# A change to a kernel

A Trainium2 kernel in raw Bass. Each change is traced through the code before it is run; then its result is given, and at the end why.

## The inputs

From the reference program:

~~~python
kernel_name = 'mk_adaln_ffn_d1_seqx_r4_5d9366'
~~~

The reference program's inputs, by name, type and shape:

~~~text
x: float32 [8, 256, 256]
cond_256: float32 [8, 64]
L0_cond_q_right: float32 [4, 64]
L0_cond_spectral_gate: float32 [1, 1, 1, 64]
L0_ffn_router_w: float32 [256, 8]
L0_ffn_router_b: float32 [8]
L0_ffn_w1: float32 [8, 256, 2048]
L0_ffn_b1: float32 [8, 2048]
L0_ffn_w2: float32 [8, 1024, 256]
L0_ffn_b2: float32 [8, 256]
~~~

## The kernel

This version passes the check below. Parts that the changes do not touch are left out, as marked.

~~~python
import concourse.bass as bass
from concourse import mybir
from contextlib import ExitStack
def adaln_moe_ffn_kernel(nc, x, cond, q_right, gate, router_w, router_b, w1, b1, w2, b2, out):
    F32 = mybir.dt.float32
    F32R = mybir.dt.float32r
    BF16 = mybir.dt.bfloat16
    F16 = mybir.dt.float16
    I32 = mybir.dt.int32
    ALU = mybir.AluOpType
    ACT = mybir.ActivationFunctionType
    AX = mybir.AxisListType
    P = 128
    BATCH, SEQ, DIM = x.shape
    TOK = BATCH * SEQ
    NB = TOK // P
    NE = router_w.shape[1]
    HID = w2.shape[1]
    QC = 4
    COLS = 32
    GROUPS = P // COLS
    QD = DIM // QC
    KH = DIM // P
    JH = QD // KH
    NC = HID // P
    ITEM = 512
    NSUB = ITEM // P
    SIZES = (256, 288, 320, 352, 384, 512)
    BLOCKS = [(size + P - 1) // P for size in SIZES]
    SPARE = TOK // ITEM - 1
    TAB = NE + SPARE
    UNIT = 1024
    W1U = KH * 2 * HID // UNIT
    W2U = HID // P * DIM // UNIT
    CPU1 = NC // W1U
    RING = 3
    CARRIED = NC + 1 - RING
    YB = 3
    BANK = (0, 1, 1, 0)
    PLACE = (0, 0, 1, 1)
    SIG_RING = 4
    BIG = 4096
    EPS = 1e-8
    x_flat = x.rearrange("b s d -> (b s) d")
    out_flat = out.rearrange("b s d -> (b s) d")
    x_rows = nc.dram_tensor("x_rows", (TOK, DIM), F32, kind="Internal").ap()
    ctx = ExitStack()
    with ctx:
        def sb(name, cols, dt=F32, rows=P):
            return ctx.enter_context(nc.sbuf_tensor(name, [rows, cols], dt))
        def ps(name):
            return ctx.enter_context(nc.psum_tensor(name, [P, 512], F32))
        def sem(name):
            return ctx.enter_context(nc.semaphore(name))
# ... lines 55 to 62 left out
        x_rot = x_tok
        sig = arena[:, 0:SIG_RING * ITEM].rearrange("p (c t) -> p c t", c=SIG_RING)
        u32 = arena[:, SIG_RING * ITEM:8 * ITEM].rearrange("p (c t) -> p c t", c=8 - SIG_RING)
        x_t = sb("x_t", NB * DIM)[:, :].rearrange("p (k t) -> p k t", k=KH)
# ... lines 67 to 71 left out
        work = sb("work", NB * P)
        logits_t = sb("logits_t", ITEM)
        y_out = [sb(f"y_out{b}", NSUB * DIM) for b in range(YB)]
        b1_t = sb("b1_t", P)
# ... lines 76 to 79 left out
        ident = sb("ident", P)
        iota = sb("iota", P)
        lower = sb("lower", P, BF16)
        ones16 = sb("ones16", P, BF16)
        ones = sb("ones", P)
# ... lines 85 to 88 left out
        spare_at = sb("spare_at", NE)
# ... lines 90 to 92 left out
        def early(rows, cols):
            taken[0] += cols
            return b2_all[0:rows, taken[0] - cols:taken[0]]
        q_rows = sb("q_rows", QD, rows=13)
        b1_rows = early(P, P)
# ... lines 98 to 110 left out
        iota16 = sb("iota16", P, BF16)
        wr = sb("wr", KH * NE)
        wr_rot = sb("wr_rot", KH * COLS)
        rb_rows = sb("rb_rows", 1)
        still = sb("still", ITEM, BF16)
        mx = sb("mx", NB)
        rank = sb("rank", NB, I32)
        in_row = sb("in_row", NE, BF16)
        e_steps = sb("e_steps", NB)
        oh = sb("oh", NB * NE, BF16)
        sm = sb("sm", 8 * NE)
        slot_q = sb("slot_q", NB, I32)
        slot_r = sb("slot_r", NB, I32)
        q16 = sb("q16", NB, BF16)
        r_f = sb("r_f", NB)
        idx_f = sb("idx_f", TAB * NSUB)
        def part(a, at, cols):
            return a[:, at:at + cols]
        TS = TAB * NSUB
        eq, cum, pos, ahead = (part(work, a * NB * NE, NB * NE) for a in range(4))
        slot_oh = part(work, 4 * NB * NE, NB * P // 2).bitcast(F16).rearrange("p (n r) -> p n r", n=NB)
        q_oh = sb("q_oh", NB * TS, F16)
        ct = sb("ct", NE * 8)
        pair = [[ps(f"{ag}{b}_ps") for ag in "ag"] for b in range(RING)]
        y_ps = [ps(f"y{h}_ps") for h in range(2)]
        xk_ps = pair[RING - 1]
        turn_ps = pair[0] + pair[1]
        early_ps, late_ps = y_ps
        consts_ready = sem("consts_ready")
        pool_chain = sem("pool_chain")
        dve_chain = sem("dve_chain")
        q_loaded = sem("q_loaded")
        wr_loaded = sem("wr_loaded")
        rb_loaded = sem("rb_loaded")
        b1_loaded = sem("b1_loaded")
# ... lines 146 to 158 left out
        b1_turned = sem("b1_turned")
        b1_t_done = sem("b1_t_done")
        x_turned = sem("x_turned")
        x_t_done = sem("x_t_done")
        x_t_done_v = sem("x_t_done_v")
        logits_t_ready = sem("logits_t_ready")
        logits_t_done = sem("logits_t_done")
        logits_ready = sem("logits_ready")
        in_row_ready = sem("in_row_ready")
        q_oh_ready = sem("q_oh_ready")
        ranks_ready = sem("ranks_ready")
        slots_ready = sem("slots_ready")
        idx_summed = sem("idx_summed")
        idx_ready = sem("idx_ready")
        s_idx_ready = sem("s_idx_ready")
        ctrl_ready = sem("ctrl_ready")
        rot_x_ready = sem("rot_x_ready")
        x_rot_done = sem("x_rot_done")
        x_rows_written = sem("x_rows_written")
# ... lines 178 to 181 left out
        gathered = [sem(f"gathered{s}") for s in range(NSUB)]
# ... lines 183 to 201 left out
        def f_size(w):
            return w & 7
        def f_expert(w):
            return (w >> 4) & (NE - 1)
        def load_last(eng):
            return eng.value_load(ctrl[0:1, 0:1], min_val=NE - 1, max_val=TAB - 1)
        def if_blocks(eng, word, body):
            with eng.If(f_size(word) < BLOCKS.index(3)):
                body(2)
            with eng.Else():
                with eng.If(f_size(word) < BLOCKS.index(4)):
                    body(3)
                with eng.Else():
                    body(4)
        def word_register(eng, name):
            return eng.alloc_register(name)
        def load_word(eng, register, i):
            eng.reg_load(register, ctrl[0:1, 1 + i:2 + i])
        def this_word(eng, register):
            return eng.snap(register, min_val=0, max_val=127)
        def spare_expert(eng, i):
            return f_expert(eng.value_load(ctrl[0:1, 1 + i:2 + i], min_val=0, max_val=127))
        def wrapped(c, i):
            return i + (2 if c >= CARRIED else 1)
        @block.sync
        def _(sp):
            sp.dma_start(q_rows[0:8, :], cond).then_inc(q_loaded, 16)
            sp.dma_start(q_rows[12:13, :], gate.rearrange("a b c j -> (a b c) j")).then_inc(q_loaded, 16)
            xv = x_flat.rearrange("(p n) d -> p n d", p=P)
            for g in range(4):
                sp.dma_start(x_tok[:, 4 * g:4 * g + 4, :], xv[:, 4 * g:4 * g + 4, :]).then_inc(x_loaded[g], 16)
            def load_w1(e, u):
                dst = w1_raw[:, u * UNIT:(u + 1) * UNIT].rearrange("p (b f) -> p b f", b=2 * KH)
                sp.dma_start(dst, w1_v[e, :, :, u * 256:(u + 1) * 256]).then_inc(w1_loaded[u], 16)
            def load_w2(e, h):
                dst = w2_raw[:, h * UNIT:(h + 1) * UNIT].rearrange("p (c d) -> p c d", d=DIM)
                sp.dma_start(dst, w2_v[e, h]).then_inc(w2_loaded[h], 16)
            def load_tile(i, e):
                for u in range(W1U):
                    sp.wait_ge(w1_split[u], i)
                    load_w1(e, u)
                for h in range(W2U):
                    sp.wait_ge(w2_split, i)
                    load_w2(e, h)
            for u in range(W1U):
                load_w1(0, u)
            for h in range(W2U):
                load_w2(0, h)
            for s in range(NSUB):
                sp.wait_ge(gathered[s], 16)
            sp.dma_start(b2_all[:, :], b2.rearrange("e d -> (e d)").partition_broadcast(P)).then_inc(b2_loaded, 16)
            for e in range(1, NE):
                load_tile(e, e)
            sp.wait_ge(ctrl_ready, 1)
            last_tile = load_last(sp)
            for i in range(NE, TAB):
                with sp.If(last_tile >= i):
                    load_tile(i, spare_expert(sp, i))
        @block.gpsimd
        def _(pool):
# ... lines 262 to 281 left out
            nc.gpsimd.iota(iota16[:, :], pattern=[[1, P]], base=0, channel_multiplier=0,
                           allow_small_or_imprecise_dtypes=True).then_inc(consts_ready, 1)
            nc.gpsimd.iota(tok_1[:, :], pattern=[[1, NB]], base=1, channel_multiplier=NB,
                           allow_small_or_imprecise_dtypes=True).then_inc(consts_ready, 1)
            nc.gpsimd.affine_select(out=lower[:, :], in_=ones16[:, :], compare_op=ALU.is_ge, fill=0.0,
                                    base=-1, pattern=[[1, P]], channel_multiplier=-1).then_inc(consts_ready, 1)
            nc.gpsimd.iota(spare_at[:, :], pattern=[[-ITEM, NE]], base=(NE - 1) * ITEM, channel_multiplier=0,
                           allow_small_or_imprecise_dtypes=True).then_inc(consts_ready, 1)
            for m, size in enumerate(SIZES[:-1]):
                last = nc.gpsimd.memset(sizes[:, m:m + 1], float(size))
            last.then_inc(consts_ready, 1)
            row_bound = pool.to_reg(TOK - 1)
            def gather(i):
                for s in range(NSUB):
                    nc.gpsimd.indirect_dma_start(
                        out=xg[:, s * DIM:(s + 1) * DIM], out_offset=None, in_=x_rows,
                        in_offset=bass.IndirectOffsetOnAxis(ap=g_idx[:, i * NSUB + s:i * NSUB + s + 1], axis=0),
                        bounds_check=row_bound, oob_is_err=False).then_inc(gathered[s], 16)
            def wait_gathered(i):
                for s in range(2, NSUB):
                    pool.wait_ge(gathered[s], (i + 1) * 16)
            def fetch(i):
                for s in range(NSUB):
                    nc.gpsimd.indirect_dma_start(
                        out=y_out[i % YB][:, s * DIM:(s + 1) * DIM], out_offset=None, in_=x_flat,
                        in_offset=bass.IndirectOffsetOnAxis(ap=g_idx[:, i * NSUB + s:i * NSUB + s + 1], axis=0),
                        bounds_check=row_bound, oob_is_err=False).then_inc(x_fetched[i % YB], 16)
            pool.wait_ge(x_rows_written, 4 * 16)
            pool.wait_ge(idx_ready, 1)
            def scatter_block(i, s):
                nc.gpsimd.indirect_dma_start(
                    out=out_flat,
                    out_offset=bass.IndirectOffsetOnAxis(ap=s_idx[:, i * NSUB + s:i * NSUB + s + 1], axis=0),
                    in_=y_out[i % YB][:, s * DIM:(s + 1) * DIM], in_offset=None,
                    bounds_check=row_bound, oob_is_err=False).then_inc(scattered[i % YB], 16)
            def scatter(i):
                for s in (0, 3, 1, 2):
                    if PLACE[s] == 0:
                        pool.wait_ge(y_done[BANK[s]], i + 2)
                    scatter_block(i, s)
            def wait_scattered(i):
                pool.wait_ge(scattered[i % YB], (i // YB + 1) * NSUB * 16)
# ... lines 324 to 345 left out
            def end_blocks(blocks):
                pool.wait_ge(last_added, 1)
                for s in range(1, min(blocks, 3)):
                    scatter_block(NE - 1, s)
                pool.wait_ge(last_added, 2)
                scatter_block(NE - 1, 0)
                if blocks == NSUB:
                    pool.wait_ge(last_added, 3)
                    scatter_block(NE - 1, 3)
                for i in range(NE - YB, NE - 1):
                    wait_scattered(i)
                pool.wait_ge(scattered[(NE - 1) % YB], ((NE - 1) // YB * NSUB + blocks) * 16)
# ... lines 358 to 369 left out
        @block.scalar
        def _(act):
            act.dma_start(q_rows[8:12, :], q_right).then_inc(q_loaded, 16)
            act.dma_start(wr[:, :], router_w.rearrange("(m k) e -> m (k e)", k=KH)).then_inc(wr_loaded, 16)
            act.wait_ge(pool_chain, 1)
            for g in range(GROUPS):
                act.dma_start(rb_rows[g * COLS:g * COLS + NE, :], router_b.rearrange("(e o) -> e o", o=1))\
                    .then_inc(rb_loaded, 16)
            act.dma_start(b1_rows[:, :], b1.rearrange("e (c f) -> (e c) f", f=P)).then_inc(b1_loaded, 16)
            for f in (0, 1, 2, 3, 4, 6):
                if f == 0:
                    act.wait_ge(sums_ready, 1)
                    nc.scalar.activation(nrm[:, 4:8], nrm[:, 0:4], ACT.Sqrt).then_inc(roots_ready, 1)
                act.wait_ge(x_turned, f + 1)
                nc.scalar.activation(x_t[:, f % 2, (f // 2) * 512:(f // 2 + 1) * 512], turn_ps[f % 4][:, :], ACT.Copy)\
                    .then_inc(x_t_done, 1)
            def w1_hi_part(i, u):
                act.wait_ge(w1_loaded[u], (i + 1) * 16)
                if i > 0:
                    act.wait_ge(a_done, (i - 1) * NC + CPU1 * (u + 1))
                nc.scalar.activation(w1_hi[:, u * UNIT:(u + 1) * UNIT], w1_raw[:, u * UNIT:(u + 1) * UNIT], ACT.Copy)\
                    .then_inc(w1_hi_done[u], 1)
            def w2_hi_part(i):
                for h in range(W2U):
                    act.wait_ge(w2_loaded[h], (i + 1) * 16)
                if i > 0:
                    act.wait_ge(mm2_done, i)
                nc.scalar.activation(w2_hi[:, :], w2_raw[:, :], ACT.Copy).then_inc(w2_hi_done, 1)
            w1_hi_part(0, 0)
            act.wait_ge(rb_loaded, GROUPS * 16)
            act.wait_ge(logits_t_ready, 1)
            nc.scalar.activation(logits_t[:, :], xk_ps[0][:, :], ACT.Identity, bias=rb_rows[:, 0:1])\
                .then_inc(logits_t_done, 1)
            x_rows_v = x_rows.rearrange("(p n) d -> p n d", p=P)
            for b in range(NB // 2):
                act.wait_ge(rot_x_ready, b + 1)
                nc.scalar.activation(x_rot[:, 2 * b:2 * b + 2, :], turn_ps[b % 4][:, :].rearrange("p (n d) -> p n d", n=2),
                                     ACT.Copy).then_inc(x_rot_done, 1)
                if b % 2 == 1:
                    act.wait_ge(x_rot_done, b + 1)
                    act.dma_start(x_rows_v[:, 2 * b - 2:2 * b + 2, :], x_rot[:, 2 * b - 2:2 * b + 2, :])\
                        .then_inc(x_rows_written, 16)
                if b == 0:
                    act.wait_ge(b1_turned, 1)
                    nc.scalar.activation(b1_t[:, :], early_ps[:, 0:P], ACT.Copy).then_inc(b1_t_done, 1)
                if b == 2:
                    w1_hi_part(0, 1)
            for u in range(2, W1U):
                w1_hi_part(0, u)
            act.sem_inc(sig_done[NC - 2], 1)
            act.sem_inc(sig_done[NC - 1], 1)
            nc.scalar.activation(table_warm[:, :], ones[:, 0:1], ACT.Sigmoid)
            w2_hi_part(0)
            def split_x(i, n):
                for k in range(KH):
                    act.wait_ge(xg_turned, i * KH + (k + 1))
                    nc.scalar.activation(xr_hi[:, k * ITEM:k * ITEM + n], xk_ps[k][:, 0:n], ACT.Copy)\
                        .then_inc(xr_hi_done[k], 1)
            def gates(i, e, c, n):
                act.wait_ge(g_done, i * NC + (c + 1))
                if c >= SIG_RING:
                    act.wait_ge(pair_free[c - SIG_RING], wrapped(c - SIG_RING, i))
                elif i > 0:
                    act.wait_ge(pair_free[c + SIG_RING], wrapped(c + SIG_RING, i - 1))
                else:
                    act.wait_ge(x_rows_written, 4 * 16)
                nc.scalar.activation(sig[:, c % SIG_RING, 0:n], pair[c % RING][1][:, 0:n], ACT.Sigmoid,
                                     bias=b1_t[:, bass.ds(e * (2 * NC) + (NC + c), 1)]).then_inc(sig_done[c], 1)
            def hi_u(i, c, n):
                act.wait_ge(pair_free[c], wrapped(c, i))
                nc.scalar.activation(u_hi[:, c * ITEM:c * ITEM + n], u32[:, c % (8 - SIG_RING), 0:n], ACT.Copy)\
                    .then_inc(u_hi_done, 1)
# ... lines 442 to 468 left out
        def _(dve):
            count = [0]
            def link(ins):
                count[0] += 1
                ins.then_inc(dve_chain, 1)
                dve.wait_ge(dve_chain, count[0])
            V = nc.vector
# ... lines 476 to 499 left out
            def signed(sgn, r0):
                for k in range(KH):
                    last = V.tensor_tensor(p4[:, k], sgn[:, :].rearrange("p (e m) -> p e m", m=QC),
                                           q3[:, k, r0:r0 + 4].unsqueeze(1).to_broadcast([P, 16, QC]), ALU.mult)
                return last
# ... lines 505 to 533 left out
            def spread(cf, mat, ready):
                c3 = cf[:, :].rearrange("p (k c) -> p k c", k=KH)
                link(V.tensor_tensor(c3, c3, nrm[:, 0:2].unsqueeze(2).to_broadcast([P, KH, QC]), ALU.mult))
                for k in range(KH):
                    V.tensor_tensor(mat[:, k * P:(k + 1) * P].rearrange("p (c j) -> p c j", c=QC),
                                    mask_j[:, :].unsqueeze(1).to_broadcast([P, QC, JH]),
                                    c3[:, k].unsqueeze(2).to_broadcast([P, QC, JH]), ALU.mult).then_inc(ready, 1)
            spread(coef_t, rot_t, rot_t_ready)
            spread(coef, rot, rot_ready)
            dve.wait_ge(wr_turned, 1)
            V.tensor_copy(wr_rot[:, :].rearrange("p (k e) -> p k e", k=KH)[:, :, 0:NE],
                          late_ps[:, 256:256 + KH * NE].rearrange("p (k e) -> p k e", k=KH)).then_inc(wr_ready, 1)
            for f in (5, 7):
                dve.wait_ge(x_turned, f + 1)
                V.tensor_copy(x_t[:, f % 2, (f // 2) * 512:(f // 2 + 1) * 512], turn_ps[f % 4][:, :])\
                    .then_inc(x_t_done_v, 1)
            dve.wait_ge(consts_ready, 8)
            V.tensor_scalar(rev[:, :], iota[:, 0:NE], -1.0, float(NE), ALU.mult, ALU.add)
            def w1_lo_part(i, u):
                dve.wait_ge(w1_hi_done[u], i + 1)
                V.tensor_tensor(w1_lo[:, u * UNIT:(u + 1) * UNIT], w1_raw[:, u * UNIT:(u + 1) * UNIT],
                                w1_hi[:, u * UNIT:(u + 1) * UNIT].bitcast(F32), ALU.subtract)\
                    .then_inc(w1_split[u], 1)
            def w2_lo_part(i):
                dve.wait_ge(w2_hi_done, i + 1)
                V.tensor_tensor(w2_lo[:, :], w2_raw[:, :],
                                w2_hi[:, :].bitcast(F32), ALU.subtract).then_inc(w2_split, 1)
            w1_lo_part(0, 0)
            en = "p (e n) -> p e n"
            ne = "p (e n) -> p n e"
            lg4 = late_ps[:, :].rearrange("p (j g z) -> p g j z", j=NB // GROUPS, g=GROUPS)[:, :, :, 0:NE]
            mx3 = mx[:, :].rearrange("p (g j) -> p g j", g=GROUPS)
            eq_en = eq[:, :].rearrange(en, n=NB)
            rev_en = rev[:, :].unsqueeze(2).to_broadcast([P, NE, NB])
            oh_en = oh[:, :].rearrange(en, n=NB)
            cum_en = cum[:, :].rearrange(en, n=NB)
            pos_en = pos[:, :].rearrange(en, n=NB)
            ahead_en = ahead[:, :].rearrange(en, n=NB)
            cnt, base, til, spare_end, spare_from, delta = (sm[:, a * NE:(a + 1) * NE] for a in range(6))
            dve.wait_ge(logits_ready, 1)
            link(V.tensor_reduce(mx3, lg4, AX.X, ALU.max))
            link(V.tensor_tensor(eq[:, :].rearrange("p (e g j) -> p g j e", e=NE, g=GROUPS), lg4,
                                 mx3.unsqueeze(3).to_broadcast([P, GROUPS, NB // GROUPS, NE]), ALU.is_ge))
            link(V.tensor_tensor(eq_en, eq_en, rev_en, ALU.mult))
            link(V.tensor_reduce(mx[:, :], eq[:, :].rearrange(ne, n=NB), AX.X, ALU.max))
            link(V.tensor_tensor(oh_en, rev_en, mx[:, :].unsqueeze(1).to_broadcast([P, NE, NB]), ALU.is_equal))
            with nc.allow_low_precision("counts up to 16"):
                V.tensor_reduce(in_row[:, :], oh_en, AX.X, ALU.add).then_inc(in_row_ready, 1)
            rows_before = xk_ps[1][:, 0:NE]
            totals = xk_ps[1][:, NE:2 * NE]
            link(V.tensor_tensor_scan(cum[:, :], ones[:, :], oh[:, :], 0.0, ALU.mult, ALU.add))
            V.tensor_scalar(e_steps[:, :], mx[:, :], -float(NSUB), float(NE * NSUB), ALU.mult, ALU.add)
            link(V.scalar_tensor_tensor(base, cum_en[:, :, NB - 1], 1.0, in_row[:, :], ALU.add, ALU.subtract))
            over = ct[:, 0:NE * SPARE].rearrange("p (e m) -> p e m", e=NE)
            dve.wait_ge(ranks_ready, 1)
            link(V.tensor_tensor(base, rows_before, base, ALU.subtract))
            V.tensor_copy(cnt, totals)
            V.scalar_tensor_tensor(over, totals.unsqueeze(2).to_broadcast([P, NE, SPARE]), 1.0 / ITEM,
                                   iota[:, 1:SPARE + 1].unsqueeze(1).to_broadcast([P, NE, SPARE]),
                                   ALU.mult, ALU.is_gt)
            link(V.tensor_tensor(pos_en, cum_en, base.unsqueeze(2).to_broadcast([P, NE, NB]), ALU.add))
            link(V.tensor_reduce(til, over, AX.X, ALU.add))
            link(V.tensor_tensor_scan(spare_end, ones[:, 0:NE], til, 0.0, ALU.mult, ALU.add))
            link(V.tensor_tensor(spare_from, spare_end, til, ALU.subtract))
            link(V.scalar_tensor_tensor(delta, spare_from, float(ITEM), spare_at[:, :], ALU.mult, ALU.add))
            link(V.scalar_tensor_tensor(ahead_en, pos_en, float(ITEM), delta.unsqueeze(2).to_broadcast([P, NE, NB]),
                                        ALU.is_ge, ALU.mult))
            link(V.tensor_tensor(pos[:, :], pos[:, :], ahead[:, :], ALU.add))
            link(V.tensor_tensor(pos[:, :], pos[:, :], oh[:, :], ALU.mult))
            with nc.allow_low_precision("whole numbers up to 2047"):
                link(V.tensor_reduce(rank[:, :], pos[:, :].rearrange(ne, n=NB), AX.X, ALU.add))
            V.tensor_single_scalar(slot_q[:, :], rank[:, :], 7, ALU.arith_shift_right)
            link(V.tensor_single_scalar(slot_r[:, :], rank[:, :], P - 1, ALU.bitwise_and))
            V.tensor_tensor(q16[:, :], slot_q[:, :], e_steps[:, :], ALU.add)
            link(V.tensor_copy(r_f[:, :], slot_r[:, :]))
            V.tensor_tensor(q_oh[:, :].rearrange("p (n q) -> p n q", n=NB),
                            iota16[:, 0:TS].unsqueeze(1).to_broadcast([P, NB, TS]),
                            q16[:, :].unsqueeze(2).to_broadcast([P, NB, TS]), ALU.is_equal).then_inc(q_oh_ready, 1)
            for n in range(NB):
                V.tensor_scalar(slot_oh[:, n, :], iota16[:, :], r_f[:, n:n + 1], tok_1[:, n:n + 1],
                                ALU.is_equal, ALU.mult).then_inc(slots_ready, 1)
            idx_ps = early_ps[:, 0:TS]
            dve.wait_ge(idx_summed, 1)
            V.tensor_scalar(g_idx[:, :], idx_ps, -1.0, 0.0, ALU.add, ALU.max).then_inc(idx_ready, 1)
            link(V.tensor_scalar(idx_f[:, 0:TS], idx_ps, 0.0, float(BIG), ALU.is_equal, ALU.mult))
            V.scalar_tensor_tensor(s_idx[:, :], idx_ps, -1.0, idx_f[:, 0:TS],
                                   ALU.add, ALU.add).then_inc(s_idx_ready, 1)
            MORE = len(SIZES) - 1
            steps = sm[:, 6 * NE:7 * NE]
            bigger = ct[:, 0:NE * MORE].rearrange("p (e m) -> p e m", m=MORE)
            link(V.tensor_tensor(bigger, cnt.unsqueeze(2).to_broadcast([P, NE, MORE]),
# ... lines 625 to 636 left out
            def split_x(i, n):
                for k in range(KH):
                    part_k = slice(k * ITEM, k * ITEM + n)
                    dve.wait_ge(xr_hi_done[k], i + 1)
                    V.tensor_tensor(xr_lo[:, part_k], xk_ps[k][:, 0:n], xr_hi[:, part_k].bitcast(F32), ALU.subtract)\
                        .then_inc(xr_lo_done[k], 1)
            def gated(i, e, c, n):
                dve.wait_ge(a_done, i * NC + (c + 1))
                dve.wait_ge(sig_done[c], wrapped(c, i))
                V.scalar_tensor_tensor(u32[:, c % (8 - SIG_RING), 0:n], pair[c % RING][0][:, 0:n], b1_t[:, bass.ds(e * (2 * NC) + c, 1)],
                                       sig[:, c % SIG_RING, 0:n], ALU.add, ALU.mult).then_inc(pair_free[c], 1)
            def lo_u(i, c, n):
                dve.wait_ge(u_hi_done, i * NC + (c + 1))
                at = c * ITEM
                V.tensor_tensor(u_lo[:, at:at + n], u32[:, c % (8 - SIG_RING), 0:n],
                                u_hi[:, at:at + n].bitcast(F32), ALU.subtract).then_inc(u_lo_done[c], 1)
            def add_b2(i, e, blocks):
                dve.wait_ge(x_fetched[i % YB], (i // YB + 1) * NSUB * 16)
                rows = y_out[i % YB][:, 0:blocks * DIM].rearrange("p (s d) -> p s d", s=blocks)
                V.tensor_tensor(rows, rows, b2_all[:, bass.ds(e * DIM, DIM)].unsqueeze(1).to_broadcast([P, blocks, DIM]),
                                ALU.add).then_inc(b2_added, 1)
            def bank_rows(i, h):
                rows = y_out[i % YB][:, :].rearrange("p (s d) -> p s d", s=NSUB)
                return rows[:, 1:3] if h else rows[:, 0:4:3]
            def add_rows(i):
                dve.wait_ge(mm2_done, i + 1)
                dve.wait_ge(b2_added, i + 1)
                for h in range(2):
                    half = bank_rows(i, h)
                    V.tensor_tensor(half, y_ps[h][:, :].rearrange("p (s d) -> p s d", s=2), half, ALU.add)\
                        .then_inc(y_done[h], 1)
# ... lines 668 to 708 left out
            dve.sem_inc(y_done[0], 1)
            dve.sem_inc(y_done[1], 1)
            dve.wait_ge(b1_t_done, 1)
            for s in range(2):
                dve.wait_ge(gathered[s], 16)
            w1_lo_part(0, 1)
            w1_lo_part(0, 2)
            dve.wait_ge(ctrl_ready, 1)
# ... lines 717 to 729 left out
        def _(pe):
            T = nc.tensor
            def keep_warm(out, times):
                for _ in range(times):
                    T.matmul(out[:, :], still[:, 0:P], still[:, :], start=True, stop=True)
# ... lines 735 to 743 left out
            for f in range(NB // 2):
# ... lines 745 to 747 left out
                for a in range(4):
                    xk = x_tok[:, 4 * (f // 2) + a, :].rearrange("p (m k) -> p k m", k=KH)
                    last = T.transpose(turn_ps[f % 4][:, a * P:(a + 1) * P], xk[:, f % 2], ident[:, :])
                last.then_inc(x_turned, 1)
                if f == 3:
                    pe.wait_ge(wr_loaded, 16)
                    pe.wait_ge(rot_t_ready, KH)
                    for k in range(KH):
                        last = T.matmul(late_ps[:, 256 + k * NE:256 + (k + 1) * NE], rot_t[:, k * P:(k + 1) * P],
                                        wr[:, k * NE:(k + 1) * NE], start=True, stop=True)
                    last.then_inc(wr_turned, 1)
            pe.wait_ge(b1_loaded, 16)
            T.transpose(early_ps[:, 0:P], b1_rows[:, :], ident[:, :]).then_inc(b1_turned, 1)
            pe.wait_ge(wr_ready, 1)
            pe.wait_ge(x_t_done, 6)
            pe.wait_ge(x_t_done_v, 2)
            for k in range(KH):
                for g in range(GROUPS):
                    last = T.matmul(xk_ps[0][g * COLS:(g + 1) * COLS, :], wr_rot[:, k * COLS:(k + 1) * COLS],
                                    x_t[:, k, g * 512:(g + 1) * 512], start=(k == 0), stop=(k == KH - 1))
            last.then_inc(logits_t_ready, 1)
            def rotate_blocks(b):
                if b >= 4:
                    pe.wait_ge(x_rot_done, b - 3)
                for n in (2 * b, 2 * b + 1):
                    for k in range(KH):
                        at = (n % 2) * DIM + k * P
                        last = T.matmul(turn_ps[b % 4][:, at:at + P], x_t[:, k, n * P:(n + 1) * P],
                                        rot[:, k * P:(k + 1) * P], start=True, stop=True)
                last.then_inc(rot_x_ready, 1)
            pe.wait_ge(rot_ready, KH)
            rotate_blocks(0)
            pe.wait_ge(logits_t_done, 1)
            for j in range(NB // GROUPS):
                last = T.transpose(late_ps[:, j * P:(j + 1) * P], logits_t[:, j * P:(j + 1) * P], ident[:, :])
            last.then_inc(logits_ready, 1)
            for b in range(1, 3):
                rotate_blocks(b)
            pe.wait_ge(consts_ready, 8)
            pe.wait_ge(in_row_ready, 1)
            T.matmul(xk_ps[1][:, 0:NE], lower[:, :], in_row[:, :], start=True, stop=True)
            T.matmul(xk_ps[1][:, NE:2 * NE], ones16[:, :], in_row[:, :], start=True, stop=True).then_inc(ranks_ready, 1)
            for b in range(3, NB // 2):
                rotate_blocks(b)
            pe.wait_ge(b1_t_done, 1)
            pe.wait_ge(q_oh_ready, 1)
            for n in range(NB):
                pe.wait_ge(slots_ready, n + 1)
                last = T.matmul(early_ps[:, 0:TS], slot_oh[:, n, :], q_oh[:, n * TS:(n + 1) * TS],
                                start=(n == 0), stop=(n == NB - 1))
            last.then_inc(idx_summed, 1)
            keep_warm(late_ps, 16)
            pe.wait_ge(ctrl_ready, 1)
# ... lines 801 to 803 left out
            def turn(subs, i16, end=True):
                for s in subs:
                    pe.wait_ge(gathered[s], i16)
                    for k in range(KH):
                        last = T.transpose(xk_ps[k][:, s * P:(s + 1) * P], xg[:, s * DIM + k * P:s * DIM + (k + 1) * P],
                                           ident[:, :])
                        if end and s == subs[-1]:
                            last.then_inc(xg_turned, 1)
            def turn_held(word, i16):
                with pe.If(f_size(word) >= BLOCKS.index(4)):
                    turn((3,), i16, end=False)
                with pe.If(f_size(word) >= BLOCKS.index(3)):
                    turn((2,), i16, end=False)
                turn((0, 1), i16)
# ... lines 818 to 828 left out
                        def w_part(w, k):
                            at = (c // CPU1) * UNIT + k * 512 + ag * 256 + (c % CPU1) * P
                            return w[:, at:at + P]
# ... lines 832 to 859 left out
            def second_product(word, at1):
                pe.wait_ge(w2_split, at1)
                for h in range(2):
                    pe.wait_ge(y_done[h], at1)
                with pe.If(f_size(word) >= BLOCKS.index(4)):
                    row_blocks((3,), at1)
                with pe.If(f_size(word) >= BLOCKS.index(3)):
                    row_blocks((2,), at1)
                row_blocks((1,), at1, done=outer_done)
                row_blocks((0,), at1, done=mm2_done)
            def by_size(word, low, high, body):
                if low == high:
                    body(low)
                    return
                middle = (low + high + 1) // 2
                with pe.If(f_size(word) < middle):
                    by_size(word, low, middle - 1, body)
                with pe.Else():
                    by_size(word, middle, high, body)
# ... lines 879 to 891 left out
_INS = ['x', 'cond_256', 'L0_cond_q_right', 'L0_cond_spectral_gate', 'L0_ffn_router_w', 'L0_ffn_router_b',
        'L0_ffn_w1', 'L0_ffn_b1', 'L0_ffn_w2', 'L0_ffn_b2']
_OUTS = [((8, 256, 256), 'float32')]
def kernel(**inputs):
# ... lines 896 to 901 left out
    for name in _INS:
        a = _np.ascontiguousarray(inputs[name])
        arrays[f"in_{name}_dram"] = a
        args.append(nc.dram_tensor(f"in_{name}_dram", a.shape, _mybir.dt.from_np(a.dtype), kind="ExternalInput").ap())
    for i, (shape, dtype) in enumerate(_OUTS):
        dt = _mybir.dt.from_np(_np.dtype(dtype))
        args.append(nc.dram_tensor(f"out_{i}_dram", shape, dt, kind="ExternalOutput").ap())
# ... lines 909 to 913 left out
~~~

## The check

Each version is built for the chip and then run in the instruction-level simulator with its race detector on. The run must end, and the outputs must be finite and agree with the reference within bounds. A version can fail by a data race, a semaphore race, a deadlock, NaN or inf, wrong values, a read of memory that it has not written, or a refusal by the build. The simulator fills memory that was never written with NaN and refuses most reads of bytes that still belong to an earlier tile.

## Change 1, to the kernel above

~~~diff
--- before.py
+++ after.py
@@ -36,6 +36,7 @@
     RING = 3
     CARRIED = NC + 1 - RING
     YB = 3
+    CONSTS = 9
     BANK = (0, 1, 1, 0)
     PLACE = (0, 0, 1, 1)
     SIG_RING = 4
@@ -116,18 +117,27 @@
         mx = sb("mx", NB)
         rank = sb("rank", NB, I32)
         in_row = sb("in_row", NE, BF16)
-        e_steps = sb("e_steps", NB)
+        e_from = sb("e_from", NB)
         oh = sb("oh", NB * NE, BF16)
         sm = sb("sm", 8 * NE)
         slot_q = sb("slot_q", NB, I32)
         slot_r = sb("slot_r", NB, I32)
-        q16 = sb("q16", NB, BF16)
+        q_f = sb("q_f", NB)
+        q_from = sb("q_from", NB)
+        past = sb("past", NB)
+        moved = sb("moved", NB)
+        over = sb("over", NE * SPARE)
+        sums = [sb(f"sums{b}", 4 + NE) for b in range(3)]
+        of_token = sb("of_token", NB * NE)
         r_f = sb("r_f", NB)
         idx_f = sb("idx_f", TAB * NSUB)
+        cnt, base, spare_from, delta = (sm[:, a * NE:(a + 1) * NE] for a in range(4))
+        til = sums[0][:, 4:4 + NE]
+        spare_end = sums[1][:, 4:4 + NE]
         def part(a, at, cols):
             return a[:, at:at + cols]
         TS = TAB * NSUB
-        eq, cum, pos, ahead = (part(work, a * NB * NE, NB * NE) for a in range(4))
+        eq, cum, pos = (part(work, a * NB * NE, NB * NE) for a in range(3))
         slot_oh = part(work, 4 * NB * NE, NB * P // 2).bitcast(F16).rearrange("p (n r) -> p n r", n=NB)
         q_oh = sb("q_oh", NB * TS, F16)
         ct = sb("ct", NE * 8)
@@ -167,6 +177,9 @@
         in_row_ready = sem("in_row_ready")
         q_oh_ready = sem("q_oh_ready")
         ranks_ready = sem("ranks_ready")
+        cnt_ready = sem("cnt_ready")
+        rank_ready = sem("rank_ready")
+        spare_ready = sem("spare_ready")
         slots_ready = sem("slots_ready")
         idx_summed = sem("idx_summed")
         idx_ready = sem("idx_ready")
@@ -226,10 +239,10 @@
         @block.sync
         def _(sp):
             sp.dma_start(q_rows[0:8, :], cond).then_inc(q_loaded, 16)
-            sp.dma_start(q_rows[12:13, :], gate.rearrange("a b c j -> (a b c) j")).then_inc(q_loaded, 16)
             xv = x_flat.rearrange("(p n) d -> p n d", p=P)
             for g in range(4):
                 sp.dma_start(x_tok[:, 4 * g:4 * g + 4, :], xv[:, 4 * g:4 * g + 4, :]).then_inc(x_loaded[g], 16)
+            sp.dma_start(b1_rows[:, :], b1.rearrange("e (c f) -> (e c) f", f=P)).then_inc(b1_loaded, 16)
             def load_w1(e, u):
                 dst = w1_raw[:, u * UNIT:(u + 1) * UNIT].rearrange("p (b f) -> p b f", b=2 * KH)
                 sp.dma_start(dst, w1_v[e, :, :, u * 256:(u + 1) * 256]).then_inc(w1_loaded[u], 16)
@@ -245,6 +258,11 @@
                     load_w2(e, h)
             for u in range(W1U):
                 load_w1(0, u)
+            x_rows_v = x_rows.rearrange("(p n) d -> p n d", p=P)
+            for b in range(1, NB // 2, 2):
+                sp.wait_ge(x_rot_done, b + 1)
+                sp.dma_start(x_rows_v[:, 2 * b - 2:2 * b + 2, :], x_rot[:, 2 * b - 2:2 * b + 2, :])\
+                    .then_inc(x_rows_written, 16)
             for h in range(W2U):
                 load_w2(0, h)
             for s in range(NSUB):
@@ -285,12 +303,47 @@
                            allow_small_or_imprecise_dtypes=True).then_inc(consts_ready, 1)
             nc.gpsimd.affine_select(out=lower[:, :], in_=ones16[:, :], compare_op=ALU.is_ge, fill=0.0,
                                     base=-1, pattern=[[1, P]], channel_multiplier=-1).then_inc(consts_ready, 1)
-            nc.gpsimd.iota(spare_at[:, :], pattern=[[-ITEM, NE]], base=(NE - 1) * ITEM, channel_multiplier=0,
+            nc.gpsimd.iota(spare_at[:, :], pattern=[[-NSUB, NE]], base=(NE - 1) * NSUB, channel_multiplier=0,
                            allow_small_or_imprecise_dtypes=True).then_inc(consts_ready, 1)
+            for a in range(3):
+                last = nc.gpsimd.memset(sums[a][:, :], 0.0)
+            last.then_inc(consts_ready, 1)
             for m, size in enumerate(SIZES[:-1]):
                 last = nc.gpsimd.memset(sizes[:, m:m + 1], float(size))
             last.then_inc(consts_ready, 1)
             row_bound = pool.to_reg(TOK - 1)
+            links = [5]
+            def link(ins):
+                links[0] += 1
+                ins.then_inc(pool_chain, 1)
+                pool.wait_ge(pool_chain, links[0])
+            G = nc.gpsimd
+            of_token_en = of_token[:, :].rearrange("p (e n) -> p e n", n=NB)
+            pool.wait_ge(consts_ready, CONSTS)
+            pool.wait_ge(cnt_ready, 1)
+            for m in range(SPARE):
+                last = G.tensor_single_scalar(over[:, m * NE:(m + 1) * NE], cnt, float((m + 1) * ITEM), ALU.is_gt)
+            link(last)
+            link(G.tensor_tensor(til, over[:, 0:NE], over[:, NE:2 * NE], ALU.add))
+            link(G.tensor_tensor(til, til, over[:, 2 * NE:3 * NE], ALU.add))
+            for step, (a, b) in zip((1, 2, 4), ((0, 1), (1, 2), (2, 1))):
+                link(G.tensor_tensor(sums[b][:, 4:4 + NE], sums[a][:, 4:4 + NE], sums[a][:, 4 - step:4 + NE - step], ALU.add))
+            pool.sem_inc(spare_ready, 1)
+            link(G.tensor_tensor(spare_from, spare_end, til, ALU.subtract))
+            link(G.tensor_single_scalar(spare_from, spare_from, float(NSUB), ALU.mult))
+            link(G.tensor_tensor(delta, spare_from, spare_at[:, :], ALU.add))
+            link(G.tensor_tensor(of_token_en, oh[:, :].rearrange("p (e n) -> p e n", n=NB),
+                                 delta.unsqueeze(2).to_broadcast([P, NE, NB]), ALU.mult))
+            for half in (4 * NB, 2 * NB):
+                link(G.tensor_tensor(of_token[:, 0:half], of_token[:, 0:half], of_token[:, half:2 * half], ALU.add))
+            link(G.tensor_tensor(moved[:, :], of_token[:, 0:NB], of_token[:, NB:2 * NB], ALU.add))
+            pool.wait_ge(rank_ready, 1)
+            link(G.tensor_single_scalar(past[:, :], q_f[:, :], float(NSUB), ALU.is_ge))
+            link(G.tensor_tensor(past[:, :], past[:, :], moved[:, :], ALU.mult))
+            link(G.tensor_tensor(past[:, :], past[:, :], e_from[:, :], ALU.add))
+            link(G.tensor_tensor(q_from[:, :], q_f[:, :], past[:, :], ALU.add))
+            for n in range(NB):
+                G.tensor_scalar(q_oh[:, n * TS:(n + 1) * TS], iota16[:, 0:TS], q_from[:, n:n + 1], None, ALU.is_equal)                    .then_inc(q_oh_ready, 1)
             def gather(i):
                 for s in range(NSUB):
                     nc.gpsimd.indirect_dma_start(
@@ -370,13 +423,13 @@
         @block.scalar
         def _(act):
             act.dma_start(q_rows[8:12, :], q_right).then_inc(q_loaded, 16)
+            act.dma_start(q_rows[12:13, :], gate.rearrange("a b c j -> (a b c) j")).then_inc(q_loaded, 16)
             act.dma_start(wr[:, :], router_w.rearrange("(m k) e -> m (k e)", k=KH)).then_inc(wr_loaded, 16)
             act.wait_ge(pool_chain, 1)
             for g in range(GROUPS):
                 act.dma_start(rb_rows[g * COLS:g * COLS + NE, :], router_b.rearrange("(e o) -> e o", o=1))\
                     .then_inc(rb_loaded, 16)
-            act.dma_start(b1_rows[:, :], b1.rearrange("e (c f) -> (e c) f", f=P)).then_inc(b1_loaded, 16)
-            for f in (0, 1, 2, 3, 4, 6):
+            for f in range(NB // 2 - 1):
                 if f == 0:
                     act.wait_ge(sums_ready, 1)
                     nc.scalar.activation(nrm[:, 4:8], nrm[:, 0:4], ACT.Sqrt).then_inc(roots_ready, 1)
@@ -395,26 +448,18 @@
                 if i > 0:
                     act.wait_ge(mm2_done, i)
                 nc.scalar.activation(w2_hi[:, :], w2_raw[:, :], ACT.Copy).then_inc(w2_hi_done, 1)
-            w1_hi_part(0, 0)
             act.wait_ge(rb_loaded, GROUPS * 16)
-            act.wait_ge(logits_t_ready, 1)
-            nc.scalar.activation(logits_t[:, :], xk_ps[0][:, :], ACT.Identity, bias=rb_rows[:, 0:1])\
-                .then_inc(logits_t_done, 1)
-            x_rows_v = x_rows.rearrange("(p n) d -> p n d", p=P)
+            for part, cols in enumerate((slice(0, 3 * P), slice(3 * P, 4 * P))):
+                act.wait_ge(logits_t_ready, part + 1)
+                nc.scalar.activation(logits_t[:, cols], xk_ps[0][:, cols], ACT.Identity, bias=rb_rows[:, 0:1])\
+                    .then_inc(logits_t_done, 1)
             for b in range(NB // 2):
                 act.wait_ge(rot_x_ready, b + 1)
                 nc.scalar.activation(x_rot[:, 2 * b:2 * b + 2, :], turn_ps[b % 4][:, :].rearrange("p (n d) -> p n d", n=2),
                                      ACT.Copy).then_inc(x_rot_done, 1)
-                if b % 2 == 1:
-                    act.wait_ge(x_rot_done, b + 1)
-                    act.dma_start(x_rows_v[:, 2 * b - 2:2 * b + 2, :], x_rot[:, 2 * b - 2:2 * b + 2, :])\
-                        .then_inc(x_rows_written, 16)
-                if b == 0:
-                    act.wait_ge(b1_turned, 1)
-                    nc.scalar.activation(b1_t[:, :], early_ps[:, 0:P], ACT.Copy).then_inc(b1_t_done, 1)
-                if b == 2:
-                    w1_hi_part(0, 1)
-            for u in range(2, W1U):
+            act.wait_ge(b1_turned, 1)
+            nc.scalar.activation(b1_t[:, :], early_ps[:, 0:P], ACT.Copy).then_inc(b1_t_done, 1)
+            for u in range(W1U):
                 w1_hi_part(0, u)
             act.sem_inc(sig_done[NC - 2], 1)
             act.sem_inc(sig_done[NC - 1], 1)
@@ -543,11 +588,9 @@
             dve.wait_ge(wr_turned, 1)
             V.tensor_copy(wr_rot[:, :].rearrange("p (k e) -> p k e", k=KH)[:, :, 0:NE],
                           late_ps[:, 256:256 + KH * NE].rearrange("p (k e) -> p k e", k=KH)).then_inc(wr_ready, 1)
-            for f in (5, 7):
-                dve.wait_ge(x_turned, f + 1)
-                V.tensor_copy(x_t[:, f % 2, (f // 2) * 512:(f // 2 + 1) * 512], turn_ps[f % 4][:, :])\
-                    .then_inc(x_t_done_v, 1)
-            dve.wait_ge(consts_ready, 8)
+            dve.wait_ge(x_turned, NB // 2)
+            V.tensor_copy(x_t[:, 1, 3 * 512:4 * 512], turn_ps[3][:, :]).then_inc(x_t_done_v, 1)
+            dve.wait_ge(consts_ready, CONSTS)
             V.tensor_scalar(rev[:, :], iota[:, 0:NE], -1.0, float(NE), ALU.mult, ALU.add)
             def w1_lo_part(i, u):
                 dve.wait_ge(w1_hi_done[u], i + 1)
@@ -558,22 +601,18 @@
                 dve.wait_ge(w2_hi_done, i + 1)
                 V.tensor_tensor(w2_lo[:, :], w2_raw[:, :],
                                 w2_hi[:, :].bitcast(F32), ALU.subtract).then_inc(w2_split, 1)
-            w1_lo_part(0, 0)
             en = "p (e n) -> p e n"
             ne = "p (e n) -> p n e"
-            lg4 = late_ps[:, :].rearrange("p (j g z) -> p g j z", j=NB // GROUPS, g=GROUPS)[:, :, :, 0:NE]
-            mx3 = mx[:, :].rearrange("p (g j) -> p g j", g=GROUPS)
+            lg = late_ps[:, :].rearrange("p (n z) -> p n z", n=NB)[:, :, 0:NE]
             eq_en = eq[:, :].rearrange(en, n=NB)
             rev_en = rev[:, :].unsqueeze(2).to_broadcast([P, NE, NB])
             oh_en = oh[:, :].rearrange(en, n=NB)
             cum_en = cum[:, :].rearrange(en, n=NB)
             pos_en = pos[:, :].rearrange(en, n=NB)
-            ahead_en = ahead[:, :].rearrange(en, n=NB)
-            cnt, base, til, spare_end, spare_from, delta = (sm[:, a * NE:(a + 1) * NE] for a in range(6))
             dve.wait_ge(logits_ready, 1)
-            link(V.tensor_reduce(mx3, lg4, AX.X, ALU.max))
-            link(V.tensor_tensor(eq[:, :].rearrange("p (e g j) -> p g j e", e=NE, g=GROUPS), lg4,
-                                 mx3.unsqueeze(3).to_broadcast([P, GROUPS, NB // GROUPS, NE]), ALU.is_ge))
+            link(V.tensor_reduce(mx[:, :], lg, AX.X, ALU.max))
+            link(V.tensor_tensor(eq[:, :].rearrange(ne, n=NB), lg, mx[:, :].unsqueeze(2).to_broadcast([P, NB, NE]),
+                                 ALU.is_ge))
             link(V.tensor_tensor(eq_en, eq_en, rev_en, ALU.mult))
             link(V.tensor_reduce(mx[:, :], eq[:, :].rearrange(ne, n=NB), AX.X, ALU.max))
             link(V.tensor_tensor(oh_en, rev_en, mx[:, :].unsqueeze(1).to_broadcast([P, NE, NB]), ALU.is_equal))
@@ -582,33 +621,19 @@
             rows_before = xk_ps[1][:, 0:NE]
             totals = xk_ps[1][:, NE:2 * NE]
             link(V.tensor_tensor_scan(cum[:, :], ones[:, :], oh[:, :], 0.0, ALU.mult, ALU.add))
-            V.tensor_scalar(e_steps[:, :], mx[:, :], -float(NSUB), float(NE * NSUB), ALU.mult, ALU.add)
+            V.tensor_scalar(e_from[:, :], mx[:, :], -float(NSUB), float(NE * NSUB), ALU.mult, ALU.add)
             link(V.scalar_tensor_tensor(base, cum_en[:, :, NB - 1], 1.0, in_row[:, :], ALU.add, ALU.subtract))
-            over = ct[:, 0:NE * SPARE].rearrange("p (e m) -> p e m", e=NE)
             dve.wait_ge(ranks_ready, 1)
+            V.tensor_copy(cnt, totals).then_inc(cnt_ready, 1)
             link(V.tensor_tensor(base, rows_before, base, ALU.subtract))
-            V.tensor_copy(cnt, totals)
-            V.scalar_tensor_tensor(over, totals.unsqueeze(2).to_broadcast([P, NE, SPARE]), 1.0 / ITEM,
-                                   iota[:, 1:SPARE + 1].unsqueeze(1).to_broadcast([P, NE, SPARE]),
-                                   ALU.mult, ALU.is_gt)
             link(V.tensor_tensor(pos_en, cum_en, base.unsqueeze(2).to_broadcast([P, NE, NB]), ALU.add))
-            link(V.tensor_reduce(til, over, AX.X, ALU.add))
-            link(V.tensor_tensor_scan(spare_end, ones[:, 0:NE], til, 0.0, ALU.mult, ALU.add))
-            link(V.tensor_tensor(spare_from, spare_end, til, ALU.subtract))
-            link(V.scalar_tensor_tensor(delta, spare_from, float(ITEM), spare_at[:, :], ALU.mult, ALU.add))
-            link(V.scalar_tensor_tensor(ahead_en, pos_en, float(ITEM), delta.unsqueeze(2).to_broadcast([P, NE, NB]),
-                                        ALU.is_ge, ALU.mult))
-            link(V.tensor_tensor(pos[:, :], pos[:, :], ahead[:, :], ALU.add))
             link(V.tensor_tensor(pos[:, :], pos[:, :], oh[:, :], ALU.mult))
             with nc.allow_low_precision("whole numbers up to 2047"):
                 link(V.tensor_reduce(rank[:, :], pos[:, :].rearrange(ne, n=NB), AX.X, ALU.add))
             V.tensor_single_scalar(slot_q[:, :], rank[:, :], 7, ALU.arith_shift_right)
             link(V.tensor_single_scalar(slot_r[:, :], rank[:, :], P - 1, ALU.bitwise_and))
-            V.tensor_tensor(q16[:, :], slot_q[:, :], e_steps[:, :], ALU.add)
+            V.tensor_copy(q_f[:, :], slot_q[:, :]).then_inc(rank_ready, 1)
             link(V.tensor_copy(r_f[:, :], slot_r[:, :]))
-            V.tensor_tensor(q_oh[:, :].rearrange("p (n q) -> p n q", n=NB),
-                            iota16[:, 0:TS].unsqueeze(1).to_broadcast([P, NB, TS]),
-                            q16[:, :].unsqueeze(2).to_broadcast([P, NB, TS]), ALU.is_equal).then_inc(q_oh_ready, 1)
             for n in range(NB):
                 V.tensor_scalar(slot_oh[:, n, :], iota16[:, :], r_f[:, n:n + 1], tok_1[:, n:n + 1],
                                 ALU.is_equal, ALU.mult).then_inc(slots_ready, 1)
@@ -618,6 +643,7 @@
             link(V.tensor_scalar(idx_f[:, 0:TS], idx_ps, 0.0, float(BIG), ALU.is_equal, ALU.mult))
             V.scalar_tensor_tensor(s_idx[:, :], idx_ps, -1.0, idx_f[:, 0:TS],
                                    ALU.add, ALU.add).then_inc(s_idx_ready, 1)
+            dve.wait_ge(spare_ready, 1)
             MORE = len(SIZES) - 1
             steps = sm[:, 6 * NE:7 * NE]
             bigger = ct[:, 0:NE * MORE].rearrange("p (e m) -> p e m", m=MORE)
@@ -709,8 +735,7 @@
             dve.sem_inc(y_done[0], 1)
             dve.sem_inc(y_done[1], 1)
             dve.wait_ge(b1_t_done, 1)
-            for s in range(2):
-                dve.wait_ge(gathered[s], 16)
+            w1_lo_part(0, 0)
             w1_lo_part(0, 1)
             w1_lo_part(0, 2)
             dve.wait_ge(ctrl_ready, 1)
@@ -749,23 +774,29 @@
                     xk = x_tok[:, 4 * (f // 2) + a, :].rearrange("p (m k) -> p k m", k=KH)
                     last = T.transpose(turn_ps[f % 4][:, a * P:(a + 1) * P], xk[:, f % 2], ident[:, :])
                 last.then_inc(x_turned, 1)
-                if f == 3:
+                if f == 5:
                     pe.wait_ge(wr_loaded, 16)
                     pe.wait_ge(rot_t_ready, KH)
                     for k in range(KH):
                         last = T.matmul(late_ps[:, 256 + k * NE:256 + (k + 1) * NE], rot_t[:, k * P:(k + 1) * P],
                                         wr[:, k * NE:(k + 1) * NE], start=True, stop=True)
                     last.then_inc(wr_turned, 1)
-            pe.wait_ge(b1_loaded, 16)
-            T.transpose(early_ps[:, 0:P], b1_rows[:, :], ident[:, :]).then_inc(b1_turned, 1)
+            def logits(g):
+                for k in range(KH):
+                    for a in range(GROUPS):
+                        last = T.matmul(xk_ps[0][a * COLS:(a + 1) * COLS, g * P:(g + 1) * P],
+                                        wr_rot[:, k * COLS:(k + 1) * COLS],
+                                        x_t[:, k, (GROUPS * g + a) * P:(GROUPS * g + a + 1) * P],
+                                        start=(k == 0), stop=(k == KH - 1))
+                return last
             pe.wait_ge(wr_ready, 1)
             pe.wait_ge(x_t_done, 6)
-            pe.wait_ge(x_t_done_v, 2)
-            for k in range(KH):
-                for g in range(GROUPS):
-                    last = T.matmul(xk_ps[0][g * COLS:(g + 1) * COLS, :], wr_rot[:, k * COLS:(k + 1) * COLS],
-                                    x_t[:, k, g * 512:(g + 1) * 512], start=(k == 0), stop=(k == KH - 1))
+            for g in range(3):
+                last = logits(g)
             last.then_inc(logits_t_ready, 1)
+            pe.wait_ge(x_t_done, 7)
+            pe.wait_ge(x_t_done_v, 1)
+            logits(3).then_inc(logits_t_ready, 1)
             def rotate_blocks(b):
                 if b >= 4:
                     pe.wait_ge(x_rot_done, b - 3)
@@ -775,23 +806,26 @@
                         last = T.matmul(turn_ps[b % 4][:, at:at + P], x_t[:, k, n * P:(n + 1) * P],
                                         rot[:, k * P:(k + 1) * P], start=True, stop=True)
                 last.then_inc(rot_x_ready, 1)
+            pe.wait_ge(logits_t_done, 1)
+            for g in range(NB // GROUPS):
+                if g == 3:
+                    pe.wait_ge(logits_t_done, 2)
+                last = T.transpose(late_ps[:, g * P:(g + 1) * P], logits_t[:, g * P:(g + 1) * P], ident[:, :])
+            last.then_inc(logits_ready, 1)
             pe.wait_ge(rot_ready, KH)
-            rotate_blocks(0)
-            pe.wait_ge(logits_t_done, 1)
-            for j in range(NB // GROUPS):
-                last = T.transpose(late_ps[:, j * P:(j + 1) * P], logits_t[:, j * P:(j + 1) * P], ident[:, :])
-            last.then_inc(logits_ready, 1)
-            for b in range(1, 3):
+            for b in range(4):
                 rotate_blocks(b)
-            pe.wait_ge(consts_ready, 8)
+            pe.wait_ge(consts_ready, CONSTS)
             pe.wait_ge(in_row_ready, 1)
             T.matmul(xk_ps[1][:, 0:NE], lower[:, :], in_row[:, :], start=True, stop=True)
             T.matmul(xk_ps[1][:, NE:2 * NE], ones16[:, :], in_row[:, :], start=True, stop=True).then_inc(ranks_ready, 1)
-            for b in range(3, NB // 2):
+            for b in range(4, NB // 2):
                 rotate_blocks(b)
+            pe.wait_ge(b1_loaded, 16)
+            T.transpose(early_ps[:, 0:P], b1_rows[:, :], ident[:, :]).then_inc(b1_turned, 1)
             pe.wait_ge(b1_t_done, 1)
-            pe.wait_ge(q_oh_ready, 1)
             for n in range(NB):
+                pe.wait_ge(q_oh_ready, n + 1)
                 pe.wait_ge(slots_ready, n + 1)
                 last = T.matmul(early_ps[:, 0:TS], slot_oh[:, n, :], q_oh[:, n * TS:(n + 1) * TS],
                                 start=(n == 0), stop=(n == NB - 1))
~~~

### Trace

1. The hunks, in order.
- `CONSTS = 9`: the new wait value for `consts_ready`.
- Buffers: `e_from`, `q_f`, `q_from`, `past`, `moved`, `over`, `sums`, `of_token` are new; `til` and `spare_end` move into `sums`; `ahead` goes.
- Semaphores: `cnt_ready`, `rank_ready`, `spare_ready`.
- SP: loses the `gate` load, takes the `b1_rows` load.
- SP: takes the `x_rows` stores, waiting on `x_rot_done`.
- Pool: `spare_at` in `NSUB` units, `sums` memsets, the spare arithmetic, linked on `pool_chain`, and `q_oh`.
- ACT: takes the `gate` load, copies f = 0..6 on `x_t_done`.
- ACT: reads `xk_ps[0]` in two parts; the `b1_t` copy and `w1_hi_part` move later.
- DVE: copies only f = 7; waits `CONSTS`.
- DVE: new `lg` view of `late_ps`.
- DVE: spare arithmetic removed; increments `cnt_ready`, `rank_ready`.
- DVE: waits `spare_ready`.
- DVE: `gathered` waits dropped, `w1_lo_part(0, 0)` moved.
- PE: `wr` matmuls at f = 5; `logits(g)` into `xk_ps[0]`, two increments of `logits_t_ready`.
- PE: transposes, rotations and the b1 transpose reordered; `q_oh_ready` waited per n.

2. Sizes. TOK = 2048, NB = 16, KH = 2, GROUPS = 4, NSUB = 4, SPARE = 3. The scan pairs `ones[:, :]` (128 columns) with `oh` (NB·NE), so NE = 8, TAB = 11, TS = 44. SBUF grows by about 1 KiB a partition; the total cannot be formed.

3. Do the logits read finished `x_t`? ACT increments `x_t_done` for f = 0..6 in order. `pe.wait_ge(x_t_done, 6)` covers f = 0..5, columns 0:1536 of both k. `logits(0)` reads blocks 0..3 and `logits(2)` blocks 8..11, which end at column 1536. `logits(3)` reads 1536:2048, written by f = 6 and f = 7, behind `x_t_done` 7 and `x_t_done_v` 1. All covered.

4. Accumulation in `xk_ps[0]`. For each g, k = 0 has `start=True` on quadrant a, columns g·128:(g+1)·128, and k = 1 adds. Group g issues both k before g+1 begins, so a later start clears only the bits of finished groups and leaves their data.

5. Who touches the bank `xk_ps[0]`, and when? It is one [128, 512] fp32 tensor, one 2 KiB bank. PE runs `last.then_inc(logits_t_ready, 1)` after g = 2, then `pe.wait_ge(x_t_done, 7)`, `pe.wait_ge(x_t_done_v, 1)`, then `logits(3)`, writing columns 384:512 on all four quadrants. ACT, at part 0, runs `act.wait_ge(logits_t_ready, part + 1)` with value 1 and reads `xk_ps[0][:, cols]`, columns 0:384 of all 128 partitions. Does anything order that read against `logits(3)`? The seventh `x_t_done` increment comes from the f = 6 copy, which stands before the read in ACT's stream, so it says nothing about the read. `x_t_done_v` comes from DVE's f = 7 copy, which never waits on `logits_t_done`. The read signals `logits_t_done`, and PE's first wait on it, `pe.wait_ge(logits_t_done, 1)`, comes after `logits(3)`. In the other direction the read needs only value 1, given before `logits(3)`. The Trainium skill, "PSUM — Partial Sum Buffer", states that two engines on one bank and quadrant collide even at disjoint columns, and that guarding goes by bank and quadrant. The ACT read and the PE writes share bank and quadrants with no edge either way: a PSUM bank conflict.

6. Layout after the transpose. `logits_t[a·32+e, g·128+t]` holds block 4g+a. Transposing puts it at `late_ps[t, g·128+a·32+e]`, so n = 4g+a with z = 32, matching `lg`. Transposes g = 0..2 follow `logits_t_done` 1; g = 3 follows 2. DVE's earlier read of `late_ps[:, 256:272]` precedes `wr_ready`, which PE has waited for.

7. `turn_ps` reuse. `rotate_blocks(0..3)` overwrite banks last read for f = 4, 5, 6 (ACT) and f = 7 (DVE), all behind the waits of step 3. b = 4 waits `x_rot_done` 1, b = 7 waits 4. The waits at the head of the f loop are left out.

8. Stores. SP runs b = 1, 3, 5, 7, waits `x_rot_done` 2, 4, 6, 8 and stores rows 0:4 up to 12:16. Four DMAs give 64, the value in `pool.wait_ge(x_rows_written, 4 * 16)`.

9. Pool arithmetic. `over` has 24 columns, written for m = 0..2; `til` sums the three slices. The prefix steps go sums0→1 (shift 1, columns 3:11), sums1→2 (shift 2, 2:10), sums2→1 (shift 4, 0:8). The pad columns 0:4 are zeroed by the memsets, and the result lands in `sums[1]`, which is `spare_end`. `of_token` folds 128→64→32→16 into `moved`. For rank 512 of expert e: `q_f` = 4, so `q_from` = 4 + 4·spare_from + 28 − 4e + 4e = 32 + 4·spare_from, which is tile 8 + spare_from, the first spare tile. For rank 130 it gives 1 + 4e.

10. Pool ordering and operands. Every Pool operand is in SBUF: `cnt` is DVE's copy of `totals`, read behind `cnt_ready`. `oh` was linked on DVE before that copy. `e_from` has no increment, but DVE's queue is strict FIFO and several linked instructions separate it from the `rank_ready` copy. `pool.sem_inc(spare_ready, 1)` is a sequencer instruction, yet it follows the `pool.wait_ge(pool_chain, ...)` of the last prefix step, so the data has landed. On `is_gt`, `is_ge`, `is_equal` and an fp16 output on GpSimd, the Trainium skill does not say; this stays open as a possible refusal.

11. Counts. `consts_ready` gains one increment and all its printed waits go from 8 to 9. The earlier increments, and those of `pool_chain` behind `links = [5]`, are left out. `q_oh_ready` now counts 1..16, and PE waits n+1 for n = 0..15. `q_loaded` still receives three DMAs; its wait is left out.

12. Is there a cycle? PE: `in_row_ready`, `ranks_ready`, rotations 4..7, b1 transpose, `b1_t_done`. ACT finishes eight rotation copies, then waits `b1_turned`, which PE gives after `rotate_blocks(7)`. Pool needs `cnt_ready` and `rank_ready`; DVE gives both before waiting on `idx_summed` or `spare_ready`. No loop forms. The index matmuls overwrite `early_ps` only behind `b1_t_done`. `b1_rows` lives in `b2_all`, whose load follows `gathered`, hence `idx_ready`, hence the b1 transpose.

13. The dropped `dve.wait_ge(gathered[s], 16)`. The printed reader of `xg` is `turn`, which holds `pe.wait_ge(gathered[s], i16)` itself. `w1_lo_part(0, 0)` keeps its `w1_hi_done` wait. The later DVE loop is left out.

14. Weighing. Values, counts and liveness hold on the printed lines. A refusal of a GpSimd operation would come earliest, at build, but no printed line or stated rule shows one. The missing edge of step 5 is absent on every schedule and is met early, before routing begins. The forecast is that the version fails by a data race: ACT reading `xk_ps[0][:, 0:384]` while `logits(3)` writes the same bank.

Verdict before the run: it fails with a data race (chance of passing: 10 in 100).

### Result

The version failed with a data race.

~~~text
PsumBankConflict: PSUM bank conflict (core 0): Activation READ(a2_ps) and the earlier PE WRITE(a2_ps) both use PSUM bank 4, partitions 0-31, and nothing orders them: the earlier instruction is PE instruction #76 and engine Activation is only synchronized with PE instructions through #71.
Prior Instruction I-4864 :  PE Matmult out=[dt.float32@a2_ps_set+384:[[512, 32], [1, 128]]] in=[dt.float32@x_t_set+3584:[[4096, 128], [1, 128]], dt.float32@wr_rot_set+32:[[64, 128], [1, 32]]] start_tensor_calc=False stop_tensor_calc=True tile_size=(128, 32) tile_position=(0, 0) 
Current Instruction I-725 : ACT Activation wait:S[logits_t_ready]>=1 out=[dt.float32@logits_t_set:[[512, 128], [1, 384]]] in=[dt.float32@a2_ps_set:[[512, 128], [1, 384]], dt.float32@rb_rows_set:[[1, 128], [1, 1]], 1, 0] func=ActivationFunctionType.Identity  update:S[logits_t_done]++1
~~~

## Trying a fix

Step 5 found this fault. `a2_ps` is `xk_ps[0]`; Activation I-725 is the part 0 read of 384 columns. PE #76, I-4864, belongs to `logits(3)`: offset +384, 128 columns, k = 1, partitions 0-31. Activation knows PE only through #71, so PE must wait for `logits_t_done` 1 before `logits(3)`.

~~~diff
--- before.py
+++ after.py
@@ -795,4 +795,5 @@
                 last = logits(g)
             last.then_inc(logits_t_ready, 1)
+            pe.wait_ge(logits_t_done, 1)
             pe.wait_ge(x_t_done, 7)
             pe.wait_ge(x_t_done_v, 1)
~~~

Part 0 now finishes before `logits(3)` writes the bank, and part 1 still waits for `logits_t_ready` 2, so the bank changes hands in order. No cycle arises: the part 0 read needs only `rb_loaded`, the first increment and ACT's earlier copies, whose PE work is already issued. Counts and space stay the same. What remains is a hidden second fault, in the left-out index code, an alias freed by the dropped `gathered` waits, or a GpSimd operation. Chance of passing: 77 in 100.

The patched version passed the check.

The run confirms the missing edge: with `pe.wait_ge(logits_t_done, 1)` before `logits(3)` the check passes, and no second fault shows (not run on a chip). The patch cures the fault with the order that one shared bank needs. It gives up the overlap of the part 0 read with `logits(3)`, but keeps the two-part split; a bank of its own for group 3 would keep both. The change's other hunks passed together and were not tested alone. The forecast's risks in left-out code were guesses.

## Why change 1 failed

The deciding rule is from the Trainium skill, "PSUM — Partial Sum Buffer": accesses of two engines are kept apart by bank and quadrant, not by address. Before the change, the single increment of `logits_t_ready` followed the last logits matmul into the bank, so ACT read after all of them. On a chip the harm comes when the accesses overlap in time: that page reports a `PSUM_COLLISION` error and mostly wrong data for the reader (not run on a chip).

The trace in hindsight. The forecast was right, and step 5 decided it. The doubt of step 10 over the GpSimd comparisons and the fp16 `q_oh` output is settled for the build: nothing was refused, and the patched version keeps those lines. Steps 7, 11 and 13 rested on left-out lines: the f-loop waits, the counts behind `CONSTS` and `links = [5]`, and the later DVE loop. The patched version leaves these unchanged and passed the check, which showed no fault in them. The trace named no second fault, and none appeared.

To carry over. When a PSUM evacuation is split so that ScalarE or VectorE reads finished columns while TensorE goes on writing later ones, check which bank and quadrants each part occupies. The parts need separate banks or quadrants, or a wait that orders the read against the later matmuls.
